# A change to a kernel

A Trainium2 kernel in raw Bass. Each change is traced through the code before it is run; then its result is given, and at the end why.

## The inputs

From the reference program:

~~~python
kernel_name = 'mk_adj_preln_d2_adj_512_576a16'
~~~

The reference program's inputs, by name, type and shape:

~~~text
x: float32 [4096, 512]
adj: float32 [4096, 4096]
L0_gnn_Wq: float32 [512, 512]
L0_gnn_bq: float32 [512]
L0_gnn_Wk: float32 [512, 512]
L0_gnn_bk: float32 [512]
L0_gnn_Wv: float32 [512, 512]
L0_gnn_bv: float32 [512]
L1_gnn_weight: float32 [512, 512]
L1_gnn_linear_i: float32 [1, 8, 64]
L1_gnn_linear_j: float32 [1, 8, 64]
~~~

## The kernel

This version passes the check below. Parts that the changes do not touch are left out, as marked.

~~~python
from contextlib import ExitStack
import concourse.bass as bass
from concourse import mybir
N, D, P = 4096, 512, 128
H, F = 8, 64
C = D // P
NT = N // P
BW = 512
NB = N // BW
Q = 4
NG = NT // Q
LAG = 2
SLOTS = 4
EPS = 1e-5
ALPHA = 0.2
BIG = 1e10
HALF = 0.5 / float(D) ** 0.5
G_UP = 1024.0
W_UP = 256.0
V_UP = 16.0
P_UP = 32768.0
class Count:
    def __init__(self, sem):
        self.sem, self.base, self.n = sem, 0, 0
    def inc(self, instruction, by=1):
        instruction.then_inc(self.sem, by)
        self.n += by
    def now(self):
        return self.base + self.n if self.n else self.base
    def enter(self, k, per):
        self.start, self.per = self.n, per
        self.base, self.n = k * per + self.start, 0
    def leave(self, times):
        assert self.n == self.per, (self.n, self.per)
        self.base, self.n = 0, self.start + times * self.per
class Tile:
    def __init__(self, k, off):
        self.t, self.par, self.n = 2 * k + off, off % 2, k + off // 2
def build(nc, x, adj, wq, bq, wk, bk, wv, bv, w1, lin_i, lin_j, out):
    f32, f16 = mybir.dt.float32, mybir.dt.float16
    i32, u32 = mybir.dt.int32, mybir.dt.uint32
    ALU, ACT, AX = mybir.AluOpType, mybir.ActivationFunctionType, mybir.AxisListType
    RMAX = bass.bass_isa.ReduceOp.max
    ds = bass.ds
    tt_dram = nc.dram_tensor("tt_scratch", (NT, P, 2 * C * P), f16, kind="Internal").ap()
    aijt_dram = nc.dram_tensor("aijt_scratch", (2 * H, N), f32, kind="Internal").ap()
    wh_dram = nc.dram_tensor("wh_scratch", (N, D), f32, kind="Internal").ap()
    with ExitStack() as ctx:
        def sb(name, shape, dt):
            return ctx.enter_context(nc.sbuf_tensor(name, shape, dt))
        def sem(name):
            return ctx.enter_context(nc.semaphore(name))
        ht = sb("ht", [P, 2, C, N], f16)
        v = sb("v", [P, 2, NT, D], f16)
        rows = sb("rows", [P, 2, N], f32)
# ... lines 56 to 62 left out
        whs = sb("whs", [P, D], f32)
        bvb = sb("bvb", [P, D], f32)
        h1s = sb("h1s", [P, 2, D], f16)
        h1t = sb("h1t", [P, 2, C, P], f16)
        ident = sb("ident", [P, P], f32)
        aij = sb("aij", [P, NT, 2 * H], f32)
        r_all = sb("r_all", [P, NT], f32)
        cm = sb("cm", [P, NB, 8], f32)
        ci = sb("ci", [P, NB, 8], u32)
        block_base = sb("block_base", [P, NB], f32)
        cidx = sb("cidx", [P, NB], f32)
        ceq = sb("ceq", [P, NB], f32)
        top = sb("top", [P, 8], f32)
        off2 = sb("off2", [P, 2], f32)
        idxf = sb("idxf", [P, 1], f32)
        idx_all = sb("idx_all", [P, NT], u32)
        gap_all = sb("gap_all", [P, NT], f32)
        bmax = sb("bmax", [P, NB], f32)
        rmax = sb("rmax", [P, 1], f32)
        shift = sb("shift", [P, 2], f32)
        sums = sb("sums", [P, 2, NB], f32)
# ... lines 84 to 105 left out
        split = gmat[:, :, :, :].rearrange("p a c n -> p (a c n)").rearrange("p (s a n) -> p s a n", s=SLOTS, a=2)
        pre = rows[:, :, :].rearrange("p a b -> p (a b)")
# ... lines 108 to 111 left out
        ttmp = [x1[:, :], y]
        bq_row, bk_row = x1[:, :], y
        w2b = whs
        rtmp = h1t[:, :, :, :].rearrange("p a c n -> p (a c n)").bitcast(f32)
        gath = ht[:, :, :, :].rearrange("p a c n -> p (a c n)").bitcast(f32)\
            .rearrange("p (t n) -> p t n", n=D)
        wh_all = vraw.rearrange("p (t n) -> p t n", n=D)
        bank = [ctx.enter_context(nc.psum_tensor(f"bank{i}", [P, BW], f32)) for i in range(8)]
        qk_ps, av_ps, wh_ps, aij_ps = bank[0:4], bank[4], bank[6], bank[7]
        wt_ps, g_ps, fold_ps, v_ps, t_ps = bank[2:8], bank[2:6], bank[6], bank[0:4], bank[4:8]
        big = ht[:, :, :, :].rearrange("p a c n -> p (a c n)").bitcast(f32)
        ajb = [big[:, 0:N], big[:, N:2 * N]]
        terms = [rows[:, 1], big[:, 2 * N:3 * N]]
        offs = rows[:, 0]
        ptf = work[:, :].bitcast(f32)[:, 0:2 * BW].rearrange("p (s n) -> p s n", s=2)
        aijt = big[:, 3 * N:3 * N + BW]
        x_rows = x.rearrange("(t p) d -> t p d", p=P)
        x_groups = x.rearrange("(g q p) d -> g p q d", q=Q, p=P)
        adj_rows = adj.rearrange("(t p) n -> t p n", p=P)
        wh_rows = wh_dram.rearrange("(t p) d -> t p d", p=P)
# ... lines 132 to 149 left out
        qk_done, s_done, shift_ok, exp_done = sem("qk_done"), sem("s_done"), sem("shift_ok"), sem("exp_done")
        p_hi, p_lo, av_done = sem("p_hi"), sem("p_lo"), sem("av_done")
        pt_in = [sem(f"pt{s}_in") for s in range(SLOTS)]
        xb_ok, x1_ok, x1_out = sem("xb_ok"), sem("x1_ok"), sem("x1_out")
        x1_stats, rstd1_ok, h1_ok = sem("x1_stats"), sem("rstd1_ok"), sem("h1_ok")
        h1_hi, h1_lo, h1t_in, wh_mm, wh_ok, wh_out, aij_ok = (
            sem("h1_hi"), sem("h1_lo"), sem("h1t_in"), sem("wh_mm"), sem("wh_ok"), sem("wh_out"), sem("aij_ok"))
        dve_step, pool_step = sem("dve_step"), sem("pool_step")
        dve_stood, pool_stood, sp_stood = sem("dve_stood"), sem("pool_stood"), sem("sp_stood")
        red_ok, redall_ok, flag_ok = sem("red_ok"), sem("redall_ok"), sem("flag_ok")
        gath_in = [sem(f"gath{g}_in") for g in range(NG)]
        out_out = sem("out_out")
        ajt_mm, ajt_ok, ajt_out = sem("ajt_mm"), sem("ajt_ok"), sem("ajt_out")
        gen_wh_in, gen_adj_in, gen_x1_in, gen_off = sem("gen_wh_in"), sem("gen_adj_in"), sem("gen_x1_in"), sem("gen_off")
        gen_aj_in = [sem("gen_aj0_in"), sem("gen_aj1_in")]
        gen_sum, gen_term, gen_shift, gen_exp = sem("gen_sum"), sem("gen_term"), sem("gen_shift"), sem("gen_exp")
        gen_tr, gen_pt, gen_av, gen_y, gen_out = sem("gen_tr"), sem("gen_pt"), sem("gen_av"), sem("gen_y"), sem("gen_out")
        gen_step = sem("gen_step")
        block = ctx.enter_context(nc.Block())
        def general(eng):
            eng.wait_ge(flag_ok, 1)
            return eng.value_load(flag[0:1, 0:1], min_val=0, max_val=1) > 0
        LOOPS = NT // 2 - 1
        def main_phase(eng, step, counts=(), per=()):
            step(Tile(0, 0), None, None)
            step(Tile(0, 1), Tile(0, 0), None)
            step(Tile(0, 2), Tile(0, 1), Tile(0, 0))
            step(Tile(0, 3), Tile(0, 2), Tile(0, 1))
            with eng.Fori(1, LOOPS) as k:
                for c, n in zip(counts, per):
                    c.enter(k - 1, n)
                step(Tile(k, 2), Tile(k, 1), Tile(k, 0))
                step(Tile(k, 3), Tile(k, 2), Tile(k, 1))
            for c, n in zip(counts, per):
                c.leave(LOOPS - 1)
            step(None, Tile(0, NT - 1), Tile(0, NT - 2))
            step(None, None, Tile(0, NT - 1))
        @block.sync
        def _(sp):
            def load_w(m, w):
                sp.dma_start(wraw[:, m], w.rearrange("(c p) n -> p c n", p=P)).then_inc(w_in[m], 16)
            def load_xg(g, par):
                sp.dma_start(xg[:, par], x_groups[g]).then_inc(xg_in[par], 16)
            def load_tb(t):
                sp.dma_start(tb[:, t].rearrange("p a c n -> p (a c n)"), tt_dram[t]).then_inc(tb_in[t], 16)
            def load_row(t):
                for g in range(NB):
                    sp.dma_start(rows[:, t, g * BW:(g + 1) * BW], adj_rows[t][:, g * BW:(g + 1) * BW])\
                        .then_inc(adj_in[t][g], 16)
                sp.dma_start(xt[:, t], x_rows[t]).then_inc(x_in[t], 16)
# ... lines 200 to 204 left out
            for b, row in ((bq, bq_row), (bk, bk_row)):
                sp.dma_start(row, b.partition_broadcast(P)).then_inc(b_rows_in, 16)
            load_w(2, wv)
            load_xg(1, 1)
            load_w(3, w1)
            for n, lin in enumerate((lin_i, lin_j)):
                sp.dma_start(linb[:, n], lin.rearrange("a h f -> (a h f)").partition_broadcast(P)).then_inc(lin_in, 16)
            sp.dma_start(bvb[:, :], bv.partition_broadcast(P)).then_inc(bv_in, 16)
            def transpose_h(g):
                for q in range(Q):
                    sp.wait_ge(h_lo, Q * g + q + 1)
                    sp.sem_inc(sp_stood, 1)
                    sp.dma_start_transpose(
                        ht[:, :, :, ds((Q * g + q) * P, P)].rearrange("p a c n -> p (a c) n"),
                        hs[:, q].rearrange("p a n -> p (a n)")).then_inc(ht_in[q], 16)
            def reload_xg(g, par):
                sp.wait_ge(xg_used, Q * (g - 1))
                load_xg(g, par)
# ... lines 223 to 249 left out
            def transpose(ta, g):
                sp.wait_ge(p_lo, NB * ta.t + g + 1)
                sp.sem_inc(sp_stood, 1)
                if not (isinstance(ta.t, int) and ta.t == 0 and g < SLOTS):
                    sp.wait_ge(av_done, NB * ta.t + g + 1 - SLOTS)
                    sp.sem_inc(sp_stood, 1)
                sp.dma_start_transpose(pt[:, g % SLOTS].rearrange("p a (b n) -> p (a b) n", n=P),
                                       split[:, g % SLOTS].rearrange("p a n -> p (a n)"))\
                    .then_inc(pt_in[g % SLOTS], 16)
            def transpose_h1(tl):
                sp.wait_ge(h1_lo, tl.t + 1)
                sp.sem_inc(sp_stood, 1)
                if not (isinstance(tl.t, int) and tl.t == 0):
                    sp.wait_ge(wh_mm, tl.t)
                    sp.sem_inc(sp_stood, 1)
                sp.dma_start_transpose(h1t[:, :, :, :].rearrange("p a c n -> p (a c) n"),
                                       h1s[:, :, :].rearrange("p a n -> p (a n)")).then_inc(h1t_in, 16)
            def step(tq, ta, tl, last=False):
                more = tq is not None and not last
                for g in range(NB):
                    if ta is not None:
                        transpose(ta, g)
                    if ta is not None and more:
                        sp.dma_start(rows[:, ta.par, g * BW:(g + 1) * BW],
                                     adj_rows[ta.t + 2][:, g * BW:(g + 1) * BW]).then_inc(adj_in[ta.par][g], 16)
                    if tl is not None and g == 1:
                        sp.wait_ge(x1_ok, tl.t + 1)
                        sp.dma_start(out_rows[tl.t], x1[:, :]).then_inc(x1_out, 16)
                    if tl is not None and g == 3:
                        transpose_h1(tl)
                        if tq is not None:
                            sp.dma_start(xt[:, tl.par], x_rows[tl.t + 2]).then_inc(x_in[tl.par], 16)
                    if tl is not None and g == 6:
                        sp.wait_ge(wh_ok, tl.t + 1)
                        sp.dma_start(wh_rows[tl.t], whs[:, :]).then_inc(wh_out, 16)
                if more:
                    sp.wait_ge(qk_done, NB * (tq.t + 1))
                    sp.dma_start(tb[:, tq.par].rearrange("p a c n -> p (a c n)"), tt_dram[tq.t + 2])\
                        .then_inc(tb_in[tq.par], 16)
            step(Tile(0, 0), None, None)
            step(Tile(0, 1), Tile(0, 0), None)
# ... lines 291 to 296 left out
            for g in range(NB):
                transpose(ta, g)
                sp.dma_start(rows[:, ta.par, g * BW:(g + 1) * BW],
                             adj_rows[ta.t + 2][:, g * BW:(g + 1) * BW]).then_inc(adj_in[ta.par][g], 16)
                if g == 1:
                    sp.wait_ge(x1_ok, tl.t + 1)
# ... lines 303 to 306 left out
                if g == 6:
                    sp.wait_ge(wh_ok, tl.t + 1)
                    sp.dma_start(wh_rows[tl.t], whs[:, :]).then_inc(wh_out, 16)
            step(Tile(0, NT - 1), Tile(0, NT - 2), Tile(0, NT - 3), last=True)
            step(None, Tile(0, NT - 1), Tile(0, NT - 2))
            step(None, None, Tile(0, NT - 1))
            sp.wait_ge(x1_out, 16 * NT)
            sp.wait_ge(wh_out, 16 * NT)
            with sp.If(general(sp)):
                for b in range(C):
                    sp.wait_ge(ajt_ok, b + 1)
                    for n in range(NG):
                        t = NG * b + n
                        sp.dma_start(aijt_dram[:, t * P:(t + 1) * P],
                                     aijt[n * 2 * H:(n + 1) * 2 * H, b * P:(b + 1) * P]).then_inc(ajt_out, 16)
                sp.wait_ge(ajt_out, 16 * NT)
                sp.wait_ge(av_done, NB * NT)
                sp.dma_start(wh_all, wh_rows.rearrange("t p n -> p t n")).then_inc(gen_wh_in, 16)
                sp.wait_ge(p_lo, NB * NT)
                with sp.Fori(0, NT) as t:
                    sp.dma_start(offs, adj_rows[ds(t, 1)].rearrange("t p n -> p (t n)")).then_inc(gen_adj_in, 16)
                    sp.dma_start(x1[:, :], out_rows[ds(t, 1)].rearrange("t p n -> p (t n)")).then_inc(gen_x1_in, 16)
                    for h in range(H):
                        if h >= 2:
                            sp.wait_ge(gen_sum, H * t + h - 1)
                        sp.dma_start(ajb[h % 2], aijt_dram[H + h:H + h + 1, :].rearrange("a n -> (a n)")
                                     .partition_broadcast(P)).then_inc(gen_aj_in[h % 2], 16)
                    sp.wait_ge(gen_y, H * t + H)
                    sp.dma_start(out_rows[ds(t, 1)].rearrange("t p n -> p (t n)"), y).then_inc(gen_out, 16)
                sp.wait_ge(gen_out, 16 * NT)
            with sp.Else():
                sp.wait_ge(out_out, 16 * NG)
        @block.gpsimd
        def _(pool):
            step_n = Count(pool_step)
            def settle():
                pool.wait_ge(pool_step, step_n.now())
            pool.memset(ident[:, :], 0.0).then_inc(ident_0, 1)
            pool.memset(mhalf[:, :], -0.5)
            pool.iota(block_base[:, :], pattern=[[BW, NB]], base=0, channel_multiplier=0,
                      allow_small_or_imprecise_dtypes=True).then_inc(consts_ok, 1)
            pool.wait_ge(ident_0, 1)
            pool.affine_select(out=ident[:, :], in_=ident[:, :], compare_op=ALU.not_equal, fill=1.0,
                               base=0, pattern=[[-1, P]], channel_multiplier=1).then_inc(ident_ok, 1)
            pool.wait_ge(consts_ok, 1)
            def rsqrt(n, stats_sem, value, done):
                pool.wait_ge(stats_sem, value)
                pool.sem_inc(pool_stood, 1)
                step_n.inc(nc.gpsimd.tensor_scalar(rstd[:, 0:n], mv[:, 0:n, 1], EPS, None, op0=ALU.add))
                settle()
                nc.gpsimd.tensor_tensor(rstd[:, 0:n], rstd[:, 0:n], mhalf[:, 0:n], ALU.pow).then_inc(done, 1)
            def t_low(g):
                for c in range(C):
                    pool.wait_ge(t_hi, 4 * g + c + 1)
                    nc.gpsimd.tensor_tensor(
                        tst[:, :, 1, c, :], ttmp[c % 2].rearrange("p (q n) -> p q n", q=Q),
                        tst[:, :, 0, c, :], ALU.subtract).then_inc(t_lo, 1)
            rsqrt(Q, x_stats, 1, rstd_ok)
            pool.wait_ge(w_in[3], 16)
# ... lines 366 to 380 left out
            t_low(NG - 1)
            def step(tq, ta, tl):
                if ta is None and tl is None:
                    pool.wait_ge(bv_in, 16)
                if ta is not None:
                    pool.wait_ge(x_in[ta.par], 16 * (ta.n + 1))
                    nc.gpsimd.tensor_tensor(xt[:, ta.par], xt[:, ta.par], bvb[:, :], ALU.add).then_inc(xb_ok, 1)
                if tl is not None:
                    rsqrt(1, x1_stats, tl.t + 1, rstd1_ok)
            main_phase(pool, step, (step_n,), (2,))
            pool.wait_ge(red_ok, 1)
            nc.gpsimd.partition_all_reduce(redall[:, :], red[:, :], P, RMAX).then_inc(redall_ok, 1)
            pool.wait_ge(wh_out, 16 * NT)
            with pool.If(general(pool)):
                pool.wait_ge(gen_out, 16 * NT)
            with pool.Else():
                pool.wait_ge(qk_done, NB * NT)
                pool.wait_ge(x1_out, 16 * NT)
                def add_rows(g):
                    pool.wait_ge(gath_in[g], 16 * Q)
                    pool.dma_start(out_rows[g * Q:(g + 1) * Q].rearrange("t p n -> p t n"), gath[:, g * Q:(g + 1) * Q],
                                   accum_op=ALU.add).then_inc(out_out, 16)
                for t in range(NT):
                    pool.indirect_dma_start(out=gath[:, t], out_offset=None, in_=wh_dram[:, :],
                                            in_offset=bass.IndirectOffsetOnAxis(idx_all[:, t:t + 1], 0))\
                        .then_inc(gath_in[t // Q], 16)
                    if t % Q == Q - 1 and t // Q >= 1:
                        add_rows(t // Q - 1)
                add_rows(NG - 1)
        @block.scalar
        def _(act):
            for n in range(C + C // 2):
                act.wait_ge(wt_mm, n + 1)
                nc.scalar.activation(wt[:, n // C, n % C], wt_ps[n % 6][:, :], ACT.Copy).then_inc(wt_act, 1)
            def h_high(g, par, q):
                act.wait_ge(h_ok, Q * g + q + 1)
                if not (isinstance(g, int) and g == 0):
                    act.wait_ge(ht_in[q], 16 * g)
                nc.scalar.activation(hs[:, q, 0], xg[:, par, q], ACT.Relu).then_inc(h_hi, 1)
            def g_high(c):
                act.wait_ge(g_mm, c + 1)
                nc.scalar.activation(gmat[:, 0, c], g_ps[c][:, :], ACT.Copy, scale=HALF * G_UP).then_inc(g_hi, 1)
            def w_high(m, dst, done):
                act.wait_ge(w_in[m], 16)
                nc.scalar.activation(dst[:, 0], wraw[:, m], ACT.Copy, scale=W_UP).then_inc(done, 1)
            def group(g, par, more=True):
                for q in range(Q):
# ... lines 428 to 458 left out
            def exps(ta, g):
                nc.scalar.activation(rows[:, ta.par, g * BW:(g + 1) * BW], rows[:, ta.par, g * BW:(g + 1) * BW],
                                     ACT.Exp, scale=2.0, bias=shift[:, ta.par:ta.par + 1],
                                     accum_out=sums[:, ta.par, g:g + 1]).then_inc(exp_done, 1)
            def step(tq, ta, tl):
                if ta is not None:
                    act.wait_ge(shift_ok, ta.t + 1)
                    exps(ta, 0)
                for g in range(NB):
                    if ta is not None:
                        if g + 1 < NB:
                            exps(ta, g + 1)
                        act.wait_ge(exp_done, NB * ta.t + g + 1)
                        if not (isinstance(ta.t, int) and ta.t == 0 and g < SLOTS):
                            act.wait_ge(pt_in[g % SLOTS], 16 * (NB // SLOTS * ta.t + g // SLOTS))
                        nc.scalar.activation(split[:, g % SLOTS, 0], rows[:, ta.par, g * BW:(g + 1) * BW],
                                             ACT.Copy, scale=P_UP)\
                            .then_inc(p_hi, 1)
                    if tl is not None and g == 2:
                        act.wait_ge(h1_ok, tl.t + 1)
                        act.wait_ge(h1t_in, 16 * tl.t)
                        nc.scalar.activation(h1s[:, 0], xt[:, tl.par], ACT.Relu).then_inc(h1_hi, 1)
                    if tl is not None and g == 5:
                        act.wait_ge(wh_mm, tl.t + 1)
                        act.wait_ge(wh_out, 16 * tl.t)
                        nc.scalar.activation(whs[:, :], wh_ps[:, :], ACT.Copy, scale=1.0 / W_UP).then_inc(wh_ok, 1)
            main_phase(act, step)
            with act.If(general(act)):
                def add(t, h):
                    act.wait_ge(gen_aj_in[h % 2], 16 * (H // 2 * t + h // 2 + 1))
                    if h >= 2:
                        act.wait_ge(gen_tr, NB * (H * t + h - 1))
                    nc.scalar.activation(terms[h % 2], ajb[h % 2], ACT.Identity,
                                         bias=aij[:, ds(t, 1), h:h + 1].rearrange("p a b -> p (a b)")).then_inc(gen_sum, 1)
                with act.Fori(0, NT) as t:
                    add(t, 0)
                    for h in range(H):
                        if h + 1 < H:
                            add(t, h + 1)
                        act.wait_ge(gen_shift, H * t + h + 1)
                        nc.scalar.activation(terms[h % 2], terms[h % 2], ACT.Exp, bias=shift[:, h % 2:h % 2 + 1],
                                             accum_out=sums[:, h % 2, 0:1]).then_inc(gen_exp, 1)
# ... lines 501 to 507 left out
        def _(dve):
            chain = Count(dve_step)
            def link(ins):
                chain.inc(ins)
            def settle():
                dve.wait_ge(dve_step, chain.now())
            def alone():
                dve.sem_inc(dve_stood, 1)
# ... lines 516 to 525 left out
            def ln_apply(g, par, q):
                if q == 0:
                    dve.wait_ge(rstd_ok, g + 1)
                nc.vector.tensor_scalar(xg[:, par, q], xg[:, par, q], mv[:, q, 0:1], rstd[:, q:q + 1],
                                        op0=ALU.subtract, op1=ALU.mult).then_inc(h_ok, 1)
            def h_low(g, par, q):
                dve.wait_ge(h_hi, Q * g + q + 1)
                nc.vector.scalar_tensor_tensor(hs[:, q, 1], xg[:, par, q], 0.0, hs[:, q, 0],
                                               ALU.max, ALU.subtract).then_inc(h_lo, 1)
            def r_of(g, par, q):
                if not (isinstance(g, int) and g == 0 and q == 0):
                    dve.wait_ge(xg_used, Q * g + q)
                nc.vector.scalar_tensor_tensor(rtmp, xg[:, par, q], 0.0, w2b[:, :], ALU.max, ALU.mult,
                                               accum_out=r_all[:, ds(Q * g + q, 1)]).then_inc(xg_used, 1)
            def v_low(g, q):
                dve.wait_ge(v_hi, 4 * g + q + 1)
                nc.vector.scalar_tensor_tensor(
                    v[:, 1, ds(4 * g + q, 1), :].rearrange("p a n -> p (a n)"), v_ps[q][:, :], V_UP / W_UP,
                    v[:, 0, ds(4 * g + q, 1), :].rearrange("p a n -> p (a n)"), ALU.mult, ALU.subtract).then_inc(v_lo, 1)
            def t_evict(g, c):
                dve.wait_ge(t_mm, C * g + c + 1)
                if not (isinstance(g, int) and g == 0 and c < 2):
                    dve.wait_ge(t_lo, C * g + c - 1)
                nc.vector.tensor_scalar(ttmp[c % 2], t_ps[c][:, :], 1.0 / G_UP, u_half[:, c:c + 1],
                                        op0=ALU.mult, op1=ALU.add).then_inc(t_tmp, 1)
# ... lines 551 to 567 left out
            def g_low(c):
                dve.wait_ge(g_hi, c + 1)
                nc.vector.scalar_tensor_tensor(gmat[:, 1, c], g_ps[c][:, :], HALF * G_UP, gmat[:, 0, c],
                                               ALU.mult, ALU.subtract).then_inc(g_lo, 1)
            def split_low(m, dst, done):
                nc.vector.scalar_tensor_tensor(dst[:, 1].rearrange("p c n -> p (c n)"),
                                               wraw[:, m].rearrange("p c n -> p (c n)"), W_UP,
                                               dst[:, 0].rearrange("p c n -> p (c n)"),
                                               ALU.mult, ALU.subtract).then_inc(done, 1)
            def fold_lin(n):
                dve.wait_ge(w1lin_ok, n + 1)
                for c in range(C):
                    ins = nc.vector.tensor_reduce(wijf[:, c, n * H:(n + 1) * H],
                                                  w1lin[n][:, c].rearrange("p (h f) -> p h f", h=H), AX.X, ALU.add)
                link(ins)
# ... lines 583 to 635 left out
            chain.leave(NG // 2 - 2)
            group(NG - 2, 0)
            group(NG - 1, 1)
            dve.wait_ge(xg_used, NT)
            nc.vector.tensor_scalar(r_all[:, :], r_all[:, :], c_half[:, 0:1], None, op0=ALU.add).then_inc(r_ok, 1)
            dve.wait_ge(r_ok, 1)
            def step(tq, ta, tl):
                if tl is not None:
                    dve.wait_ge(exp_done, NB * (tl.t + 1))
                    link(nc.vector.reduce_sum(tot[:, 0:1], sums[:, tl.par], AX.X))
                    settle()
                    link(nc.vector.tensor_scalar(tot[:, 1:2], tot[:, 0:1], P_UP * V_UP, None, op0=ALU.mult))
                    settle()
                    link(nc.vector.reciprocal(rinv[:, 0:1], tot[:, 1:2]))
# ... lines 650 to 653 left out
                    nc.vector.scalar_tensor_tensor(x1[:, :], av_ps[:, :], rinv[:, 0:1], xt[:, tl.par],
                                                   ALU.mult, ALU.add).then_inc(x1_ok, 1)
                    dve.wait_ge(x1_ok, tl.t + 1)
                    link(nc.vector.bn_stats(stats[:, 0], x1[:, :]))
                    settle()
                    alone()
                    nc.vector.bn_aggr(mv[:, 0], stats[:, 0]).then_inc(x1_stats, 1)
                for g in range(NB):
                    if ta is not None:
                        dve.wait_ge(p_hi, NB * ta.t + g + 1)
                        nc.vector.scalar_tensor_tensor(split[:, g % SLOTS, 1], rows[:, ta.par, g * BW:(g + 1) * BW],
                                                       P_UP, split[:, g % SLOTS, 0],
                                                       ALU.mult, ALU.subtract).then_inc(p_lo, 1)
                    if tq is not None:
                        s = rows[:, tq.par, g * BW:(g + 1) * BW]
                        dve.wait_ge(adj_in[tq.par][g], 16 * (tq.n + 1))
                        alone()
                        link(nc.vector.max(cm[:, g], s))
                        settle()
                        alone()
                        nc.vector.max_index(ci[:, g], cm[:, g], s)
                        dve.wait_ge(qk_done, NB * tq.t + g + 1)
                        nc.vector.scalar_tensor_tensor(s, qk_ps[g % 4][:, :], r_all[:, ds(tq.t, 1)], s,
                                                       ALU.add, ALU.add).then_inc(s_done, 1)
                        dve.wait_ge(s_done, NB * tq.t + g + 1)
                        link(nc.vector.reduce_max(bmax[:, g:g + 1], s, AX.X))
                        if g == NB - 1:
# ... lines 681 to 693 left out
                    if tl is not None and g == 5:
                        dve.wait_ge(wh_mm, tl.t + 1)
                        nc.vector.tensor_scalar(aij[:, ds(tl.t, 1), :].rearrange("p a n -> p (a n)"),
                                                aij_ps[:, 0:2 * H], 1.0 / W_UP, None, op0=ALU.mult).then_inc(aij_ok, 1)
                if tq is not None:
                    settle()
# ... lines 700 to 704 left out
                    link(nc.vector.tensor_tensor(cidx[:, :], cidx[:, :], block_base[:, :], ALU.add))
                    link(nc.vector.tensor_scalar(off2[:, :], top[:, 0:2], 1.0, BIG, op0=ALU.subtract, op1=ALU.mult))
                    settle()
                    link(nc.vector.tensor_tensor(cidx[:, :], cidx[:, :], ceq[:, :], ALU.mult))
                    link(nc.vector.tensor_tensor(gap_all[:, ds(tq.t, 1)], off2[:, 0:1], off2[:, 1:2], ALU.subtract))
                    settle()
                    link(nc.vector.reduce_max(idxf[:, :], cidx[:, :], AX.X))
                    settle()
                    link(nc.vector.tensor_copy(idx_all[:, ds(tq.t, 1)], idxf[:, :]))
            per_step = 4 + 2 * NB + 1 + 8
            main_phase(dve, step, (chain,), (2 * per_step,))
            dve.wait_ge(aij_ok, NT)
            settle()
            nc.vector.tensor_reduce(red[:, 0:1], gap_all[:, :], AX.X, ALU.min, negate=True)
            nc.vector.tensor_reduce(red[:, 1:2], aij[:, :, 0:H], AX.XY, ALU.max, apply_absolute_value=True)
            nc.vector.tensor_reduce(red[:, 2:3], aij[:, :, H:2 * H], AX.XY, ALU.max, apply_absolute_value=True)
            nc.vector.memset(red[:, 3:4], 0.0).then_inc(red_ok, 1)
            dve.wait_ge(redall_ok, 1)
            link(nc.vector.tensor_tensor(flagf[:, 0:1], redall[:, 1:2], redall[:, 2:3], ALU.add))
            settle()
            link(nc.vector.tensor_scalar(flagf[:, 0:1], flagf[:, 0:1], 4.0, 200.0, op0=ALU.mult, op1=ALU.add))
            settle()
            link(nc.vector.tensor_tensor(flagf[:, 1:2], flagf[:, 0:1], redall[:, 0:1], ALU.add))
            settle()
            nc.vector.tensor_scalar(flag[:, :], flagf[:, 1:2], 0.0, None, op0=ALU.is_gt).then_inc(flag_ok, 1)
            with dve.If(general(dve)):
                for b in range(C):
                    dve.wait_ge(ajt_mm, b + 1)
                    nc.vector.tensor_copy(aijt[:, b * P:(b + 1) * P], bank[b][:, 0:P]).then_inc(ajt_ok, 1)
                def front(t, h):
                    s = terms[h % 2]
                    dve.wait_ge(gen_sum, H * t + h + 1)
                    gen.inc(nc.vector.scalar_tensor_tensor(s, s, ALPHA, s, ALU.mult, ALU.max))
# ... lines 738 to 744 left out
                def back(t, h):
                    dve.wait_ge(gen_exp, H * t + h + 1)
                    gen.inc(nc.vector.reciprocal(rinv[:, h % 2:h % 2 + 1], sums[:, h % 2, 0:1]))
                    dve.wait_ge(gen_step, gen.now())
                    dve.wait_ge(gen_av, NB * (H * t + h + 1))
                    o = slice(h * F, (h + 1) * F)
                    nc.vector.scalar_tensor_tensor(y[:, o], bank[4 + h % 2][:, 0:F], rinv[:, h % 2:h % 2 + 1], x1[:, o],
                                                   ALU.mult, ALU.add).then_inc(gen_y, 1)
                gen = Count(gen_step)
                with dve.Fori(0, NT) as t:
# ... lines 755 to 761 left out
                        if h >= 1:
                            back(t, h - 1)
                    back(t, H - 1)
                    dve.wait_ge(gen_out, 16 * (t + 1))
                gen.leave(NT)
            with dve.Else():
                dve.wait_ge(out_out, 16 * NG)
        @block.tensor
        def _(pe):
            def split_mm(dst, parts, cs, first=True, last=True):
                for n, c in enumerate(cs):
                    (ah, al), (bh, bl) = parts(c)
                    for m, (a, b) in enumerate(((ah, bh), (ah, bl), (al, bh))):
                        ins = nc.tensor.matmul(dst, a, b, start=first and n == 0 and m == 0,
                                               stop=last and n == len(cs) - 1 and m == 2)
                return ins
# ... lines 778 to 825 left out
            def step(tq, ta, tl):
                for g in range(NB):
                    if tq is not None:
                        if g == 0:
                            pe.wait_ge(tb_in[tq.par], 16 * (tq.n + 1))
                        if isinstance(tq.t, int) and tq.t == 0:
                            if g == 0:
                                pe.wait_ge(v_lo, NT)
                        if not (isinstance(tq.t, int) and tq.t == 0 and g < 4):
                            pe.wait_ge(s_done, NB * tq.t + g - 3)
                        j = slice(g * BW, (g + 1) * BW)
                        split_mm(qk_ps[g % 4][:, :],
                                 lambda c: ((tb[:, tq.par, 0, c], tb[:, tq.par, 1, c]), (ht[:, 0, c, j], ht[:, 1, c, j])),
                                 range(C)).then_inc(qk_done, 1)
                    if ta is not None:
                        if isinstance(ta.t, int) and ta.t == 0 and g == 0:
                            pe.wait_ge(t_tmp, NT)
                            pe.wait_ge(w1_lo, 1)
                            pe.wait_ge(wij_ok, 1)
                        if g >= LAG:
                            product(ta, g - LAG)
                    if tl is not None and g == 4:
                        pe.wait_ge(h1t_in, 16 * (tl.t + 1))
                        pe.wait_ge(aij_ok, tl.t)
                        pe.wait_ge(wh_ok, tl.t)
                        split_mm(wh_ps[:, :], lambda c: ((h1t[:, 0, c], h1t[:, 1, c]), (w1p[:, 0, c], w1p[:, 1, c])),
                                 range(C))
                        split_mm(aij_ps[:, 0:2 * H],
                                 lambda c: ((h1t[:, 0, c], h1t[:, 1, c]), (wij[:, 0, c], wij[:, 1, c])),
                                 range(C)).then_inc(wh_mm, 1)
                if ta is not None:
                    for g in range(NB - LAG, NB):
                        product(ta, g)
            def product(ta, g):
                pe.wait_ge(pt_in[g % SLOTS], 16 * (NB // SLOTS * ta.t + g // SLOTS + 1))
                if g == 0:
                    pe.wait_ge(x1_ok, ta.t)
                for b in range(BW // P):
                    j = g * (BW // P) + b
                    o = slice(b * P, (b + 1) * P)
                    ins = split_mm(av_ps[:, :],
                                   lambda c: ((pt[:, g % SLOTS, 0, o], pt[:, g % SLOTS, 1, o]), (v[:, 0, j], v[:, 1, j])),
                                   range(1), first=j == 0, last=j == NT - 1)
                ins.then_inc(av_done, 1)
            main_phase(pe, step)
            with pe.If(general(pe)):
                pe.wait_ge(aij_ok, NT)
                pe.wait_ge(s_done, NB * NT)
                pe.wait_ge(p_lo, NB * NT)
                flat = aij[:, :, :].rearrange("p t n -> p (t n)")
                for b in range(C):
                    nc.tensor.transpose(bank[b][:, 0:P], flat[:, b * P:(b + 1) * P], ident[:, :]).then_inc(ajt_mm, 1)
                pe.wait_ge(ajt_ok, C)
                pe.wait_ge(x1_ok, NT)
                pe.wait_ge(gen_wh_in, 16)
                with pe.Fori(0, NT) as t:
                    for h in range(H):
# ... lines 883 to 885 left out
                        for g in range(NB + 1):
                            if g < NB:
                                if NB * h + g >= 4:
                                    pe.wait_ge(gen_pt, NB * (H * t + h) + g - 3)
                                for b in range(BW // P):
                                    j = g * BW + b * P
                                    ins = nc.tensor.transpose(bank[g % 4][:, b * P:(b + 1) * P],
                                                              terms[h % 2][:, j:j + P], ident[:, :])
                                ins.then_inc(gen_tr, 1)
                            if g >= 1:
                                pe.wait_ge(gen_pt, NB * (H * t + h) + g)
                                for b in range(BW // P):
                                    j = (g - 1) * (BW // P) + b
                                    ins = nc.tensor.matmul(bank[4 + h % 2][:, 0:F], ptf[:, (g - 1) % 2, b * P:(b + 1) * P],
                                                           wh_all[:, j, h * F:(h + 1) * F], start=j == 0, stop=j == NT - 1)
                                ins.then_inc(gen_av, 1)
                    pe.wait_ge(gen_y, H * (t + 1))
_INS = ['x', 'adj', 'L0_gnn_Wq', 'L0_gnn_bq', 'L0_gnn_Wk', 'L0_gnn_bk', 'L0_gnn_Wv', 'L0_gnn_bv',
        'L1_gnn_weight', 'L1_gnn_linear_i', 'L1_gnn_linear_j']
_OUTS = [((N, D), 'float32')]
def kernel(**inputs):
    import numpy as _np
    import concourse.bacc as _bacc
    from concourse import mybir as _mybir
# ... lines 910 to 912 left out
    for name in _INS:
        a = _np.ascontiguousarray(inputs[name])
        arrays[f"in_{name}_dram"] = a
        args.append(nc.dram_tensor(f"in_{name}_dram", a.shape, _mybir.dt.from_np(a.dtype), kind="ExternalInput").ap())
    for i, (shape, dtype) in enumerate(_OUTS):
        dt = _mybir.dt.from_np(_np.dtype(dtype))
        args.append(nc.dram_tensor(f"out_{i}_dram", shape, dt, kind="ExternalOutput").ap())
# ... lines 920 to 923 left out
~~~

## The check

Each version is built for the chip and then run in the instruction-level simulator with its race detector on. The run must end, and the outputs must be finite and agree with the reference within bounds. A version can fail by a data race, a semaphore race, a deadlock, NaN or inf, wrong values, a read of memory that it has not written, or a refusal by the build. The simulator fills memory that was never written with NaN and refuses most reads of bytes that still belong to an earlier tile.

## Change 1, to the kernel above

~~~diff
--- before.py
+++ after.py
@@ -10,6 +10,7 @@
 Q = 4
 NG = NT // Q
 LAG = 2
+SPLIT_1, SPLIT_2 = 16, 24
 SLOTS = 4
 EPS = 1e-5
 ALPHA = 0.2
@@ -18,6 +19,7 @@
 G_UP = 1024.0
 W_UP = 256.0
 V_UP = 16.0
+LATE_UP = 16.0
 P_UP = 32768.0
 class Count:
     def __init__(self, sem):
@@ -44,6 +46,7 @@
     ds = bass.ds
     tt_dram = nc.dram_tensor("tt_scratch", (NT, P, 2 * C * P), f16, kind="Internal").ap()
     aijt_dram = nc.dram_tensor("aijt_scratch", (2 * H, N), f32, kind="Internal").ap()
+    idx_dram = nc.dram_tensor("idx_scratch", (NT, P), f16, kind="Internal").ap()
     wh_dram = nc.dram_tensor("wh_scratch", (N, D), f32, kind="Internal").ap()
     with ExitStack() as ctx:
         def sb(name, shape, dt):
@@ -74,7 +77,9 @@
         ceq = sb("ceq", [P, NB], f32)
         top = sb("top", [P, 8], f32)
         off2 = sb("off2", [P, 2], f32)
-        idxf = sb("idxf", [P, 1], f32)
+        idxf_all = sb("idxf_all", [P, NT], f32)
+        idx16 = sb("idx16", [NT, P], f16)
+        pcol = sb("pcol", [P, 1], f32)
         idx_all = sb("idx_all", [P, NT], u32)
         gap_all = sb("gap_all", [P, NT], f32)
         bmax = sb("bmax", [P, NB], f32)
@@ -115,10 +120,14 @@
         rtmp = h1t[:, :, :, :].rearrange("p a c n -> p (a c n)").bitcast(f32)
         gath = ht[:, :, :, :].rearrange("p a c n -> p (a c n)").bitcast(f32)\
             .rearrange("p (t n) -> p t n", n=D)
+        late = h1s
+        idx_row = pre[:, 0:N // 2].bitcast(f16)
+        one_hot = pre[:, N // 2:N].bitcast(f16)
         wh_all = vraw.rearrange("p (t n) -> p t n", n=D)
         bank = [ctx.enter_context(nc.psum_tensor(f"bank{i}", [P, BW], f32)) for i in range(8)]
         qk_ps, av_ps, wh_ps, aij_ps = bank[0:4], bank[4], bank[6], bank[7]
         wt_ps, g_ps, fold_ps, v_ps, t_ps = bank[2:8], bank[2:6], bank[6], bank[0:4], bank[4:8]
+        idxt_ps, fix_ps = bank[5], bank[0:4]
         big = ht[:, :, :, :].rearrange("p a c n -> p (a c n)").bitcast(f32)
         ajb = [big[:, 0:N], big[:, N:2 * N]]
         terms = [rows[:, 1], big[:, 2 * N:3 * N]]
@@ -157,6 +166,10 @@
         dve_step, pool_step = sem("dve_step"), sem("pool_step")
         dve_stood, pool_stood, sp_stood = sem("dve_stood"), sem("pool_stood"), sem("sp_stood")
         red_ok, redall_ok, flag_ok = sem("red_ok"), sem("redall_ok"), sem("flag_ok")
+        aij_zero, wh_zero = sem("aij_zero"), sem("wh_zero")
+        idx_ok, idxt_mm, idx16_ok, idx16_out = sem("idx_ok"), sem("idxt_mm"), sem("idx16_ok"), sem("idx16_out")
+        idx_row_in, one_hot_ok = sem("idx_row_in"), sem("one_hot_ok")
+        late_hi, late_lo, fix_mm, sum_ok = sem("late_hi"), sem("late_lo"), sem("fix_mm"), sem("sum_ok")
         gath_in = [sem(f"gath{g}_in") for g in range(NG)]
         out_out = sem("out_out")
         ajt_mm, ajt_ok, ajt_out = sem("ajt_mm"), sem("ajt_ok"), sem("ajt_out")
@@ -170,7 +183,7 @@
             eng.wait_ge(flag_ok, 1)
             return eng.value_load(flag[0:1, 0:1], min_val=0, max_val=1) > 0
         LOOPS = NT // 2 - 1
-        def main_phase(eng, step, counts=(), per=()):
+        def main_phase(eng, step, counts=(), per=(), before=None, between=None):
             step(Tile(0, 0), None, None)
             step(Tile(0, 1), Tile(0, 0), None)
             step(Tile(0, 2), Tile(0, 1), Tile(0, 0))
@@ -182,7 +195,11 @@
                 step(Tile(k, 3), Tile(k, 2), Tile(k, 1))
             for c, n in zip(counts, per):
                 c.leave(LOOPS - 1)
+            if before:
+                before()
             step(None, Tile(0, NT - 1), Tile(0, NT - 2))
+            if between:
+                between()
             step(None, None, Tile(0, NT - 1))
         @block.sync
         def _(sp):
@@ -210,6 +227,8 @@
             for n, lin in enumerate((lin_i, lin_j)):
                 sp.dma_start(linb[:, n], lin.rearrange("a h f -> (a h f)").partition_broadcast(P)).then_inc(lin_in, 16)
             sp.dma_start(bvb[:, :], bv.partition_broadcast(P)).then_inc(bv_in, 16)
+            sp.wait_ge(aij_zero, 1)
+            sp.dma_start(wh_rows[NT - 1], aij[:, :, :].rearrange("p t n -> p (t n)")).then_inc(wh_zero, 16)
             def transpose_h(g):
                 for q in range(Q):
                     sp.wait_ge(h_lo, Q * g + q + 1)
@@ -269,6 +288,13 @@
                 for g in range(NB):
                     if ta is not None:
                         transpose(ta, g)
+                    if ta is not None and tq is None and g == 1:
+                        sp.wait_ge(idx16_ok, 1)
+                        sp.dma_start(idx_dram, idx16[:, :]).then_inc(idx16_out, 16)
+                    if ta is not None and tq is None and g == 5:
+                        sp.wait_ge(idx16_out, 16)
+                        sp.dma_start(idx_row, idx_dram.rearrange("t p -> (t p)").partition_broadcast(P))\
+                            .then_inc(idx_row_in, 16)
                     if ta is not None and more:
                         sp.dma_start(rows[:, ta.par, g * BW:(g + 1) * BW],
                                      adj_rows[ta.t + 2][:, g * BW:(g + 1) * BW]).then_inc(adj_in[ta.par][g], 16)
@@ -279,7 +305,7 @@
                         transpose_h1(tl)
                         if tq is not None:
                             sp.dma_start(xt[:, tl.par], x_rows[tl.t + 2]).then_inc(x_in[tl.par], 16)
-                    if tl is not None and g == 6:
+                    if tl is not None and g == 6 and not (tq is None and ta is None):
                         sp.wait_ge(wh_ok, tl.t + 1)
                         sp.dma_start(wh_rows[tl.t], whs[:, :]).then_inc(wh_out, 16)
                 if more:
@@ -311,8 +337,13 @@
             step(None, Tile(0, NT - 1), Tile(0, NT - 2))
             step(None, None, Tile(0, NT - 1))
             sp.wait_ge(x1_out, 16 * NT)
-            sp.wait_ge(wh_out, 16 * NT)
             with sp.If(general(sp)):
+                for g in range(NG):
+                    sp.wait_ge(gath_in[g], 16 * Q)
+                sp.wait_ge(wh_ok, NT)
+                sp.dma_start(wh_rows[NT - 1], whs[:, :]).then_inc(wh_out, 16)
+                sp.wait_ge(wh_out, 16 * NT)
+                sp.wait_ge(one_hot_ok, 1)
                 for b in range(C):
                     sp.wait_ge(ajt_ok, b + 1)
                     for n in range(NG):
@@ -344,6 +375,9 @@
             pool.memset(ident[:, :], 0.0).then_inc(ident_0, 1)
             pool.memset(mhalf[:, :], -0.5)
             pool.iota(block_base[:, :], pattern=[[BW, NB]], base=0, channel_multiplier=0,
+                      allow_small_or_imprecise_dtypes=True)
+            pool.memset(aij[:, :, :], 0.0).then_inc(aij_zero, 1)
+            pool.iota(pcol[:, :], pattern=[[1, 1]], base=0, channel_multiplier=1,
                       allow_small_or_imprecise_dtypes=True).then_inc(consts_ok, 1)
             pool.wait_ge(ident_0, 1)
             pool.affine_select(out=ident[:, :], in_=ident[:, :], compare_op=ALU.not_equal, fill=1.0,
@@ -387,26 +421,30 @@
                     nc.gpsimd.tensor_tensor(xt[:, ta.par], xt[:, ta.par], bvb[:, :], ALU.add).then_inc(xb_ok, 1)
                 if tl is not None:
                     rsqrt(1, x1_stats, tl.t + 1, rstd1_ok)
-            main_phase(pool, step, (step_n,), (2,))
+            def gather(t0, t1):
+                for t in range(t0, t1):
+                    pool.indirect_dma_start(out=gath[:, t], out_offset=None, in_=wh_dram[:, :],
+                                            in_offset=bass.IndirectOffsetOnAxis(idx_all[:, t:t + 1], 0))\
+                        .then_inc(gath_in[t // Q], 16)
+            def first_gathers():
+                pool.wait_ge(idx_ok, 1)
+                pool.wait_ge(qk_done, NB * NT)
+                pool.wait_ge(wh_zero, 16)
+                pool.wait_ge(wh_out, 16 * (NT - 1))
+                gather(0, SPLIT_1)
+            main_phase(pool, step, (step_n,), (2,), between=first_gathers)
+            gather(SPLIT_1, SPLIT_2)
             pool.wait_ge(red_ok, 1)
             nc.gpsimd.partition_all_reduce(redall[:, :], red[:, :], P, RMAX).then_inc(redall_ok, 1)
-            pool.wait_ge(wh_out, 16 * NT)
+            gather(SPLIT_2, NT)
             with pool.If(general(pool)):
                 pool.wait_ge(gen_out, 16 * NT)
             with pool.Else():
-                pool.wait_ge(qk_done, NB * NT)
                 pool.wait_ge(x1_out, 16 * NT)
-                def add_rows(g):
-                    pool.wait_ge(gath_in[g], 16 * Q)
+                for g in range(NG):
+                    pool.wait_ge(sum_ok, Q * (g + 1))
                     pool.dma_start(out_rows[g * Q:(g + 1) * Q].rearrange("t p n -> p t n"), gath[:, g * Q:(g + 1) * Q],
                                    accum_op=ALU.add).then_inc(out_out, 16)
-                for t in range(NT):
-                    pool.indirect_dma_start(out=gath[:, t], out_offset=None, in_=wh_dram[:, :],
-                                            in_offset=bass.IndirectOffsetOnAxis(idx_all[:, t:t + 1], 0))\
-                        .then_inc(gath_in[t // Q], 16)
-                    if t % Q == Q - 1 and t // Q >= 1:
-                        add_rows(t // Q - 1)
-                add_rows(NG - 1)
         @block.scalar
         def _(act):
             for n in range(C + C // 2):
@@ -480,6 +518,10 @@
                         nc.scalar.activation(h1s[:, 0], xt[:, tl.par], ACT.Relu).then_inc(h1_hi, 1)
                     if tl is not None and g == 5:
                         act.wait_ge(wh_mm, tl.t + 1)
+                        if ta is None:
+                            act.wait_ge(h1t_in, 16 * NT)
+                            nc.scalar.activation(late[:, 0], wh_ps[:, :], ACT.Copy, scale=LATE_UP / W_UP)\
+                                .then_inc(late_hi, 1)
                         act.wait_ge(wh_out, 16 * tl.t)
                         nc.scalar.activation(whs[:, :], wh_ps[:, :], ACT.Copy, scale=1.0 / W_UP).then_inc(wh_ok, 1)
             main_phase(act, step)
@@ -639,7 +681,15 @@
             dve.wait_ge(xg_used, NT)
             nc.vector.tensor_scalar(r_all[:, :], r_all[:, :], c_half[:, 0:1], None, op0=ALU.add).then_inc(r_ok, 1)
             dve.wait_ge(r_ok, 1)
+            def p_low(ta, g):
+                dve.wait_ge(p_hi, NB * ta.t + g + 1)
+                nc.vector.scalar_tensor_tensor(split[:, g % SLOTS, 1], rows[:, ta.par, g * BW:(g + 1) * BW],
+                                               P_UP, split[:, g % SLOTS, 0],
+                                               ALU.mult, ALU.subtract).then_inc(p_lo, 1)
             def step(tq, ta, tl):
+                ahead = 2 if tq is None and ta is not None else 0
+                for g in range(ahead):
+                    p_low(ta, g)
                 if tl is not None:
                     dve.wait_ge(exp_done, NB * (tl.t + 1))
                     link(nc.vector.reduce_sum(tot[:, 0:1], sums[:, tl.par], AX.X))
@@ -659,11 +709,12 @@
                     alone()
                     nc.vector.bn_aggr(mv[:, 0], stats[:, 0]).then_inc(x1_stats, 1)
                 for g in range(NB):
-                    if ta is not None:
-                        dve.wait_ge(p_hi, NB * ta.t + g + 1)
-                        nc.vector.scalar_tensor_tensor(split[:, g % SLOTS, 1], rows[:, ta.par, g * BW:(g + 1) * BW],
-                                                       P_UP, split[:, g % SLOTS, 0],
-                                                       ALU.mult, ALU.subtract).then_inc(p_lo, 1)
+                    if ta is not None and g >= ahead:
+                        p_low(ta, g)
+                    if ta is not None and tq is None and g == 3:
+                        dve.wait_ge(idxt_mm, 1)
+                        nc.vector.tensor_scalar(idx16[:, :], idxt_ps[0:NT, 0:P], float((NT - 1) * P), None,
+                                                op0=ALU.subtract).then_inc(idx16_ok, 1)
                     if tq is not None:
                         s = rows[:, tq.par, g * BW:(g + 1) * BW]
                         dve.wait_ge(adj_in[tq.par][g], 16 * (tq.n + 1))
@@ -708,17 +759,28 @@
                     link(nc.vector.tensor_tensor(cidx[:, :], cidx[:, :], ceq[:, :], ALU.mult))
                     link(nc.vector.tensor_tensor(gap_all[:, ds(tq.t, 1)], off2[:, 0:1], off2[:, 1:2], ALU.subtract))
                     settle()
-                    link(nc.vector.reduce_max(idxf[:, :], cidx[:, :], AX.X))
+                    link(nc.vector.reduce_max(idxf_all[:, ds(tq.t, 1)], cidx[:, :], AX.X))
                     settle()
-                    link(nc.vector.tensor_copy(idx_all[:, ds(tq.t, 1)], idxf[:, :]))
+                    link(nc.vector.tensor_copy(idx_all[:, ds(tq.t, 1)], idxf_all[:, ds(tq.t, 1)]))
             per_step = 4 + 2 * NB + 1 + 8
-            main_phase(dve, step, (chain,), (2 * per_step,))
+            dve.wait_ge(wh_zero, 16)
+            def all_argmax():
+                settle()
+                dve.sem_inc(idx_ok, 1)
+            def make_one_hot():
+                dve.wait_ge(idx_row_in, 16)
+                nc.vector.tensor_scalar(one_hot, idx_row, pcol[:, 0:1], None, op0=ALU.is_equal).then_inc(one_hot_ok, 1)
+            main_phase(dve, step, (chain,), (2 * per_step,), before=all_argmax, between=make_one_hot)
             dve.wait_ge(aij_ok, NT)
             settle()
             nc.vector.tensor_reduce(red[:, 0:1], gap_all[:, :], AX.X, ALU.min, negate=True)
             nc.vector.tensor_reduce(red[:, 1:2], aij[:, :, 0:H], AX.XY, ALU.max, apply_absolute_value=True)
             nc.vector.tensor_reduce(red[:, 2:3], aij[:, :, H:2 * H], AX.XY, ALU.max, apply_absolute_value=True)
             nc.vector.memset(red[:, 3:4], 0.0).then_inc(red_ok, 1)
+            dve.wait_ge(late_hi, 1)
+            dve.wait_ge(wh_ok, NT)
+            nc.vector.scalar_tensor_tensor(late[:, 1], wh_ps[:, :], LATE_UP / W_UP, late[:, 0],
+                                           ALU.mult, ALU.subtract).then_inc(late_lo, 1)
             dve.wait_ge(redall_ok, 1)
             link(nc.vector.tensor_tensor(flagf[:, 0:1], redall[:, 1:2], redall[:, 2:3], ALU.add))
             settle()
@@ -728,6 +790,8 @@
             settle()
             nc.vector.tensor_scalar(flag[:, :], flagf[:, 1:2], 0.0, None, op0=ALU.is_gt).then_inc(flag_ok, 1)
             with dve.If(general(dve)):
+                for g in range(NG):
+                    dve.wait_ge(gath_in[g], 16 * Q)
                 for b in range(C):
                     dve.wait_ge(ajt_mm, b + 1)
                     nc.vector.tensor_copy(aijt[:, b * P:(b + 1) * P], bank[b][:, 0:P]).then_inc(ajt_ok, 1)
@@ -765,7 +829,12 @@
                     dve.wait_ge(gen_out, 16 * (t + 1))
                 gen.leave(NT)
             with dve.Else():
-                dve.wait_ge(out_out, 16 * NG)
+                for t in range(NT):
+                    dve.wait_ge(fix_mm, t + 1)
+                    if t % Q == 0:
+                        dve.wait_ge(gath_in[t // Q], 16 * Q)
+                    nc.vector.scalar_tensor_tensor(gath[:, t], fix_ps[t % 4][:, :], 1.0 / LATE_UP, gath[:, t],
+                                                   ALU.mult, ALU.add).then_inc(sum_ok, 1)
         @block.tensor
         def _(pe):
             def split_mm(dst, parts, cs, first=True, last=True):
@@ -867,7 +936,10 @@
                                    lambda c: ((pt[:, g % SLOTS, 0, o], pt[:, g % SLOTS, 1, o]), (v[:, 0, j], v[:, 1, j])),
                                    range(1), first=j == 0, last=j == NT - 1)
                 ins.then_inc(av_done, 1)
-            main_phase(pe, step)
+            def transpose_argmax():
+                pe.wait_ge(idx_ok, 1)
+                nc.tensor.transpose(idxt_ps[0:NT, 0:P], idxf_all[:, :], ident[:, :]).then_inc(idxt_mm, 1)
+            main_phase(pe, step, before=transpose_argmax)
             with pe.If(general(pe)):
                 pe.wait_ge(aij_ok, NT)
                 pe.wait_ge(s_done, NB * NT)
@@ -900,6 +972,17 @@
                                                            wh_all[:, j, h * F:(h + 1) * F], start=j == 0, stop=j == NT - 1)
                                 ins.then_inc(gen_av, 1)
                     pe.wait_ge(gen_y, H * (t + 1))
+            with pe.Else():
+                pe.wait_ge(late_lo, 1)
+                pe.wait_ge(one_hot_ok, 1)
+                pe.wait_ge(s_done, NB * NT)
+                for t in range(NT):
+                    if t >= 4:
+                        pe.wait_ge(sum_ok, t - 3)
+                    for a in range(2):
+                        ins = nc.tensor.matmul(fix_ps[t % 4][:, :], one_hot[:, t * P:(t + 1) * P], late[:, a],
+                                               start=a == 0, stop=a == 1)
+                    ins.then_inc(fix_mm, 1)
 _INS = ['x', 'adj', 'L0_gnn_Wq', 'L0_gnn_bq', 'L0_gnn_Wk', 'L0_gnn_bk', 'L0_gnn_Wv', 'L0_gnn_bv',
         'L1_gnn_weight', 'L1_gnn_linear_i', 'L1_gnn_linear_j']
 _OUTS = [((N, D), 'float32')]
~~~

### Trace

1. Hunks in order.
   - Constants `SPLIT_1, SPLIT_2`, `LATE_UP`; DRAM `idx_scratch` (32,128) f16.
   - SBUF: `idxf` becomes `idxf_all` [128,32] f32; new `idx16` [32,128] f16 and `pcol`.
   - Aliases: `late` is `h1s`; `idx_row` and `one_hot` are halves of `rows[:, 0]`; `idxt_ps` is bank 5; `fix_ps` is banks 0-3.
   - New semaphores; hooks `before` and `between` in `main_phase`.
   - SP: zero-write of `wh_rows[NT - 1]`; index DMAs at g 1 and 5; no `whs` store for tile 31 outside the general branch; general-branch waits.
   - Pool: `aij` memset, `pcol` iota; gathers in three parts; the out accumulate waits on `sum_ok`.
   - ACT: `late[:, 0]`. DVE: `p_low` ahead by two, `idx16`, `one_hot`, `late[:, 1]`, sums into `gath`. PE: index transpose, `pe.Else` with 64 matmuls.

2. Start-up. `consts_ok` now sits on the `pcol` iota, behind `block_base` and the `aij` memset. Does it still cover `block_base`? All three are on Pool's FIFO, each Q7 core runs its shares in order, and an instruction completes once all eight have finished, so the last one's completion covers the earlier ones. The wait on `consts_ok` is Pool's own. The zero DMA moves `aij` [128, 32*16 = 512] f32 into rows of 512, after `aij_zero`. DVE runs `dve.wait_ge(wh_zero, 16)` before the main phase, so no `aij` write meets that read.

3. Chain count. Does `per_step` still hold? `idxf_all` keeps one `link` on `reduce_max` and one on the copy; `p_low` had none before and has none now. The loop runs k = 1..14, k = 14 giving tiles 30 and 31; `leave(14)` follows. `all_argmax` then settles on the full count and increments `idx_ok`, so every column of `idx_all` and `idxf_all` has landed.

4. PE transpose. `idxf_all` [128,32] with `ident` gives [32,128] f32 in bank 5. Main-phase banks are 0-3, 4, 6, 7, and early `t_ps` use of bank 5 ended before `pe.wait_ge(t_tmp, NT)`. Could PE block DVE here? DVE's step (31,30,29) needs PE's qk, the tile-29 products and `wh_mm`, all issued before the hook. No cycle.

5. Step (None,31,30), SP waiting for `idx16_ok` after transpose(31,1). DVE reaches that instruction at g = 3, after p_low 0..3.
   - p_hi(31,3) waits `pt_in[3]` >= 16*62, satisfied by tile 30's transposes.
   - ACT at g = 2 waits `h1_ok` 31 and `h1t_in` 480; tile 29's transpose was issued in the previous step.
   - The two early p_low need only p_hi(31,0) and (31,1), which ACT produces before any wait for x1. PE's product(31,0) waits `x1_ok` 31, which DVE produces afterwards.
   - transpose(31,0) needs `av_done` >= 245, that is product(30,4), before the PE hook.

   The printed waits make no cycle. The DVE h1 lines are partly omitted; the printed waits show no dependence from them on SP's later work.

6. `rows[:, 0]` reuse. The idx DMA goes out at g = 5, after transpose(31,5) waited `p_lo` >= 254. Tile 31 has parity 1, tile 30 parity 0. That `p_lo` puts DVE past every tile-30 read, and its `p_hi` puts ACT past them too. No row reload is pending, because `last=True` suppresses it. DRAM order is held by `sp.wait_ge(idx16_out, 16)`. The DMA covers bytes 0-8191 of the row; `one_hot` covers 8192-16383. Disjoint.

7. Values. `idx16` is idx - 3968, from -3968 to 127. Is f16 enough? Integers to 2048 are exact, and larger magnitudes stay negative, so none rounds into 0..127. `one_hot[k, t*128+i]` is 1 where row i of tile t picks row k of tile 31. The matmul gives `one_hot.T @ late`, [128,512]. A gather from tile 31 reads the zeros and the matmul supplies the row; otherwise the matmul gives 0. Both operands are f16, the output is one fp32 bank, and `late` hi plus lo is scaled by 16 and divided back.

8. `late` over `h1s`. Could the last h1 transpose still read it? ACT waits `h1t_in` 16*32 first, the full count for 32 transposes, which the Trainium skill gives as the point where DMA data has landed. DVE writes `late[:, 1]` after `late_hi`. Bank 6 is read by ACT twice, then by DVE after `wh_ok` 32: no ACT/DVE collision, which by the Trainium skill even two reads would raise.

9. `wh_out` count. Tiles 0..30 store 31 times: 496. Pool waits 16*31, ACT for tile 31 waits 16*31, and the removed `16 * NT` waits survive only in the general branch, where SP issues the 32nd store after the gathers. No wait is left short.

10. Gathers. `first_gathers` waits `idx_ok`, `qk_done` 256 (ht free), `wh_zero`, `wh_out` 496. Does the 31st store need Pool? It needs ACT's `wh_ok` 31, hence Pool's rsqrt for tile 30, issued before the hook. Later gathers follow those waits. Up to 32 can now be queued without the old `add_rows` waits between; the number of DMAs is unchanged, and the skill gives no exact ring count to set against it.

11. Final loop. t = 0..3: PE writes banks 0-3 after `s_done` 256, so DVE has left the qk banks. t = 4 waits `sum_ok` 1, the release of bank 0. t = 31 waits 28. DVE waits `fix_mm` t+1, plus `gath_in` 64 at each group start, and takes one PSUM input. Pool group 0 waits `sum_ok` 4, group 7 waits 32, after `x1_out` 512. SP waits for all of `out_out`, so DVE's dropped wait leaves the end covered.

12. General branch. SP and DVE wait every `gath_in` before writing over `ht`; ACT's first write to `big` follows SP's `gen_aj_in`; SP's `offs` load follows `one_hot_ok`. No gap.

13. Space grows by about 124 + 256 + 4 bytes per partition plus padding. The total cannot be formed, since several tensors are omitted.

14. Weighing. No fault was found on the printed lines. The riskiest access is the broadcast of `idx_row` into live `rows`, closed by the `p_lo` wait in `transpose(ta, 5)`. Next is `late` over `h1s`, closed by `act.wait_ge(h1t_in, 16 * NT)`. What remains is unseen space and aliasing. The forecast is a pass.

Verdict before the run: it passes the check (chance of passing: 82 in 100).

### Result

The version passed the check.

## Why change 1 passed

A near version failed with a data race:

~~~text
PsumBankConflict: PSUM bank conflict (core 0): DVE READ(bank6) and the earlier Activation READ(bank6) both use PSUM bank 6, partitions 0-31, and nothing orders them: the earlier instruction is Activation instruction #685 and engine DVE is only synchronized with Activation instructions through #684.
Prior Instruction I-1856 : ACT Activation wait:S[wh_out]>=496 out=[dt.float32@whs_set:[[512, 128], [1, 512]]] in=[dt.float32@bank6_set:[[512, 128], [1, 512]], 0, 0.00390625, 0] func=ActivationFunctionType.Copy  update:S[wh_ok]++1
[cut]
~~~

From that version to this one:

~~~diff
--- before.py
+++ after.py
@@ -779,4 +779,5 @@
             nc.vector.memset(red[:, 3:4], 0.0).then_inc(red_ok, 1)
             dve.wait_ge(late_hi, 1)
+            dve.wait_ge(wh_ok, NT)
             nc.vector.scalar_tensor_tensor(late[:, 1], wh_ps[:, :], LATE_UP / W_UP, late[:, 0],
                                            ALU.mult, ALU.subtract).then_inc(late_lo, 1)
~~~

The easiest break is on `wh_ps`, bank 6, in the last tile. ACT now reads it twice: first into `late[:, 0]`, raising `late_hi`, then into `whs`, raising `wh_ok`. DVE also reads it, for `late[:, 1]`.

`dve.wait_ge(late_hi, 1)` covers only ACT's first read. The second, held by `act.wait_ge(wh_out, 16 * tl.t)` with tile 31 giving 496, may still run. `dve.wait_ge(wh_ok, NT)` closes this: `wh_ok` reaches 32 when that last copy completes.

The near version lacks that line, the only difference shown. Its message says two reads of bank 6 were unordered. The earlier one is ACT #685, waiting for `wh_out` 496, scaling by 0.00390625 (1/256) and raising `wh_ok`: the `whs` copy. DVE was synchronized only through #684, likely the `late[:, 0]` copy. The message cuts off before printing the DVE instruction; it is likely the `late[:, 1]` one.

The rule that two engines may not share a bank and quadrant, reads included, comes from the message and from the Trainium skill's PSUM page, which measured ScalarE reads colliding with VectorE reads on trn2. No chip run of this kernel is shown.

The trace in hindsight. Step 8 decided it: "Bank 6 is read by ACT twice, then by DVE after `wh_ok` 32", and it gave the reads-against-reads rule. The last step, however, ranks the `idx_row` broadcast and `late` over `h1s` as riskiest and leaves bank 6 out, though that is where the near version failed.

Step 5 leaned in part on omitted DVE lines and step 13 could form no total; the pass settles both for the build and the simulator. Step 10's doubt about the ring count led to no reported fault there; nothing shown says whether the simulator models the ring, and no chip run is shown. The general branch of step 12 may not have been taken; no printed result shows which branch ran.

To carry over. When a change adds a second read of a PSUM bank on one engine and a reader on another, check that the other engine waits for the last of those reads, not only for the one whose data it needs.
